# A change to a kernel

A Trainium2 kernel in raw Bass. Each change is traced through the code before it is run; then its result is given, and at the end why.

## The inputs

From the reference program:

~~~python
kernel_name = 'mk_vit_tower_postln_d2_tok_img768_r4_66b065'
~~~

The reference program's inputs, by name, type and shape:

~~~text
x: float32 [32, 3, 84, 84]
L0_tok_conv_w: float32 [192, 3, 16, 16]
L0_tok_conv_b: float32 [192]
L0_tok_pos_table: float32 [1024, 192]
L0_attn_Wq: float32 [192, 48]
L0_attn_Wkv: float32 [192, 384]
L0_attn_Wproj: float32 [192, 192]
L0_attn_bproj: float32 [192]
L0_ffn_Wg: float32 [192, 8]
L0_ffn_W1: float32 [8, 192, 768]
L0_ffn_b1: float32 [8, 768]
L0_ffn_W2: float32 [8, 768, 192]
L0_ffn_b2: float32 [8, 192]
L1_attn_Wq: float32 [192, 384]
L1_attn_Wk: float32 [192, 384]
L1_attn_Wv: float32 [192, 192]
L1_attn_lambda_p: float32 [12, 1, 1]
L1_attn_Wo: float32 [192, 192]
L1_attn_bo: float32 [192]
L1_ffn_Wg: float32 [8, 192]
L1_ffn_bg: float32 [8]
L1_ffn_Wqkv: float32 [576, 192]
L1_ffn_bqkv: float32 [576]
L1_ffn_Wproj: float32 [192, 192]
L1_ffn_bproj: float32 [192]
L1_ffn_A: float32 [8, 16, 192]
L1_ffn_ba: float32 [8, 16]
L1_ffn_Bm: float32 [8, 576, 16]
L1_ffn_bb: float32 [8, 576]
~~~

## The kernel

This version passes the check below. Parts that the changes do not touch are left out, as marked.

~~~python
from contextlib import ExitStack
import concourse.bass as bass
from concourse import mybir
F32 = mybir.dt.float32
F32R = mybir.dt.float32r
BF16 = mybir.dt.bfloat16
I32 = mybir.dt.int32
ALU = mybir.AluOpType
ACT = mybir.ActivationFunctionType
AX = mybir.AxisListType
B, CIN, IMG, PATCH = 32, 3, 84, 16
SIDE = 32
NB = IMG // PATCH
N = NB * NB
T = B * N
C = 192
CA, CB = 128, C - 128
KP = CIN * PATCH * PATCH
KCH = KP // 128
TT = (T + 127) // 128
TP = TT * 128
PAIRS = (TT + 1) // 2
IG = 4
G = B // IG
# ... lines 25 to 27 left out
E, HID = 8, 768
HC = HID // 128
TOPK = 2
PICKS = TOPK * TT
# ... lines 32 to 40 stand in the diff
KV = 2 * C
WC = 256
H1, D1 = 12, 16
# ... lines 44 to 47 left out
MOEC = [("tri", 128), ("every", 128), ("iota128", 128), ("ids", 3 * PICKS), ("thr", THR), ("before", (E + 1) * E), ("over", E),
        ("iota_blk", NBLK), ("spare_row", NBLK)]
EXACT = 3 * 128 + 3 * PICKS
# ... lines 51 to 55 left out
def rows(t):
    return min(128, T - 128 * t)
def view(ap, dims):
    return bass.AP(tensor=ap.tensor, offset=ap.offset, ap=[list(ap.ap[0])] + [list(d) for d in dims])
def build(nc, io):
    with ExitStack() as ctx:
        def sb(name, shape, dt=F32, scope=ctx):
            return scope.enter_context(nc.sbuf_tensor(name, shape, dt))
        def sem(name):
            return ctx.enter_context(nc.semaphore(name))
        ps = ctx.enter_context(nc.psum_tensor("ps", [128, 8, 512], F32))
        consts = sb("consts", [128, sum(w for _, w in CONSTS)])
        w0a, w0b = (sb(n, [r, sum(w for _, w in cols)]) for n, r, cols in (("w0a", 128, W0A), ("w0b", CB + 1, W0B)))
        w1a, w1b = (sb(n, [r, sum(w for _, w in cols)]) for n, r, cols in (("w1a", 128, W1A), ("w1b", 104, W1B)))
        def col(pack, cols, name, r0=0, r1=None):
            at = 0
            for n, width in cols:
                if n == name:
                    return pack[r0:r1 if r1 else pack.shape[0], at:at + width]
# ... lines 75 to 79 left out
        moec = sb("moec", [128, sum(w for _, w in MOEC)])
        moec_h = sb("moec_h", [128, EXACT], BF16)
        tri, every, iota128, ids = (col(moec_h, MOEC[:4], n) for n in ("tri", "every", "iota128", "ids"))
        thresholds, before, over_base = (col(moec, MOEC, n) for n in ("thr", "before", "over"))
        iota_blk, spare_row = (col(moec, MOEC, n) for n in ("iota_blk", "spare_row"))
# ... lines 85 to 88 left out
        b2r = col(w0b, W0B, "b2", 0, E)
# ... lines 90 to 93 left out
        at_a, at_b = (sum(w for _, w in cols[:k]) for cols, k in ((W1A, 5), (W1B, 4)))
# ... lines 95 to 101 left out
        x_tok = sb("x_tok", [128, TT, C])
# ... lines 103 to 107 left out
        xa = sb("xa", [CA, TP])
        xb = sb("xb", [CB + 1, TP])
        xpa = sb("xpa", [CA, 32 * B])
        xpb = sb("xpb", [104, 32 * B])
        gate_w = sb("gate_w", [128, 8, G, E])
        gate_s = sb("gate_s", [128, 6, G])
        gates = sb("gates", [128, G, E])
        gatesT = sb("gatesT", [E, T])
        s0 = view(h_tok[:, 0, 0:1], [[16 * D0, 2], [D0, 16], [1, D0]])
        e0 = view(x_tok[:, 0, 0:1], [[16 * D0, 2], [D0, 16], [1, D0]])
        early = ExitStack()
        k0 = sb("k0", [128, G, H0, 32], scope=early)
        v0 = sb("v0", [128, 4, H0, IG, D0], scope=early)
        q0 = sb("q0", [128, 2, 2, B // 2, N], scope=early)
# ... lines 122 to 126 left out
        pat_lo = sb("pat_lo", [128, 2, CA + T], F32R, scope=early)
        early.close()
        late = ExitStack()
        v_bd = sb("v_bd", [128, B, 3, 64], scope=late)
        p1 = sb("p1", [128, 2, 3, HQ, 32], scope=late)
# ... lines 132 to 141 stand in the diff
        sb("beside_wqk", [128, 2336], scope=late)
        qT = sb("qT", [128, 3, 2, HALF + 8], scope=late)
# ... lines 144 to 151 stand in the diff
            pos = sb("pos", [128, 2, N], scope=first)
            wkv_hi = sb("wkv_hi", [128, 2, KV], F32R, scope=first)
            wkv_lo = sb("wkv_lo", [128, 2, KV], F32R, scope=first)
            warm = sb("warm", [128, 128], scope=first)
            x0_hi = sb("x0_hi", [CA, 32 * B], F32R, scope=first)
            x0_lo = sb("x0_lo", [CA, 32 * B], F32R, scope=first)
            x0_tail = sb("x0_tail", [128, 32 * B], F32R, scope=first)
        over_cmp = sb("over_cmp", [128, E * THR], scope=ffn)
        over_count = sb("over_count", [128, E], scope=ffn)
        over_part = sb("over_part", [128, E + 1, E], scope=ffn)
        over_at = sb("over_at", [128, E + 1], scope=ffn)
        over_to = sb("over_to", [128, E], scope=ffn)
        places = sb("places", [128, 2, TT, E], scope=ffn)
        picked = sb("picked", [128, TOPK, TT, E], scope=ffn)
        pick_at = sb("pick_at", [128, 2, PICKS], scope=ffn)
        pick_mask = sb("pick_mask", [128, TT, E], BF16, scope=ffn)
        slots = sb("slots", [128, 2, PICKS], I32, scope=ffn)
        slot_row = sb("slot_row", [128, PICKS], BF16, scope=ffn)
        in_row = sb("in_row", [128, PICKS, 128], BF16, scope=ffn)
        in_blk = sb("in_blk", [128, PICKS, NBLK], BF16, scope=ffn)
        blk_ids = sb("blk_ids", [128, PICKS, NBLK, 3], BF16, scope=ffn)
        found = sb("found", [128, NBLK, 3], scope=ffn)
        from_at = sb("from_at", [128, NBLK], scope=ffn)
        blk_cmp = sb("blk_cmp", [128, NDYN, E], scope=ffn)
        blk_sum = sb("blk_sum", [128, NDYN], scope=ffn)
        blk_expert = sb("blk_expert", [128, NDYN], I32, scope=ffn)
        unused = sb("unused", [128, NBLK], scope=ffn)
        from_row = sb("from_row", [128, NBLK], I32, scope=ffn)
# ... lines 180 to 189 stand in the diff
        x_lo = sb("x_lo", [CA, T], F32R)
        xt_hi = sb("xt_hi", [128, T], F32R)
        xt_lo = sb("xt_lo", [128, T], F32R)
        v_f = sb("v_f", [128, G, C])
        hw_tok = sb("hw_tok", [128, G, 128])
        p1T = sb("p1T", [128, 2, 3, 128])
        oa = sb("oa", [CA, T])
# ... lines 197 to 201 left out
        w_in = [sem(f"w_in{b}") for b in range(WBUF)]
        rows_out = sem("rows_out")
        gathered = [sem(f"gathered{b}") for b in range(XBUF)]
        scattered = [sem(f"scattered{b}") for b in range(YBUF)]
        y2_in = [sem(f"y2_in{p}") for p in range(PAIRS)]
        out_sent = sem("out_sent")
        pool_set = sem("pool_set")
        vbd_zero = sem("vbd_zero")
# ... lines 210 to 212 left out
        chunk_done, conv_done = sem("chunk_done"), sem("conv_done")
# ... lines 214 to 219 left out
        kv_ready = sem("kv_ready")
# ... lines 221 to 228 left out
        proj_ready = sem("proj_ready")
# ... lines 230 to 233 left out
        x_cast, x_split, x_twice = sem("x_cast"), sem("x_split"), sem("x_twice")
        logits_ready, logits_read = sem("logits_ready"), sem("logits_read")
        shift_ready, gexp_ready, gates_ready = sem("shift_ready"), sem("gexp_ready"), sem("gates_ready")
        gT_ready, gT_done = sem("gT_ready"), sem("gT_done")
        gT_dve = sem("gT_dve")
        picks_ready, ranks_ready = sem("picks_ready"), sem("ranks_ready")
        onehot_ready, ids_ready = sem("onehot_ready"), sem("ids_ready")
        from_ready, to_ready, expert_ready = sem("from_ready"), sem("to_ready"), sem("expert_ready")
# ... lines 242 to 248 stand in the diff
        ch_act, ch_dve = sem("ch_act"), sem("ch_dve")
        v_ready, v_flat, v_placed = sem("v_ready"), sem("v_flat"), sem("v_placed")
        e_scaled = sem("e_scaled")
# ... lines 252 to 256 left out
        def wait(eng, s, value):
            if not isinstance(value, int) or value > 0:
                eng.wait_ge(s, value)
        X_BANK = [6, 7, 0, 1]
        TURN = {2: 0, 3: 1}
        def tok_bank(first, t):
            return ps[0:rows(t), first + t // 2, (t % 2) * C:(t % 2) * C + C]
        def spread(dst, src, j):
            whole = 512 // N
            cut = 512 - whole * N
            if j == 0:
                return [(view(dst[:, 0:1], [[32, whole], [1, N]]), view(src[:, 0:1], [[N, whole], [1, N]])),
                        (dst[:, 32 * whole:32 * whole + cut], src[:, whole * N:512])]
            rest = N - cut
            return [(dst[:, 32 * whole + cut:32 * whole + N], src[:, 0:rest]),
                    (view(dst[:, 32 * (whole + 1):32 * (whole + 1) + 1], [[32, B - whole - 1], [1, N]]),
                     view(src[:, rest:rest + 1], [[N, B - whole - 1], [1, N]]))]
        def dense(x):
            return x.rearrange("p (b n) -> p b n", n=N)
        def unpadded(x):
            return view(x[:, 0:1], [[32, B], [1, N]])
# ... lines 278 to 284 left out
        def images(x, n):
            return view(x[:, 32 * HALF_IMG * n:32 * HALF_IMG * n + 1], [[32, HALF_IMG], [1, N]])
        def tokens(x, n):
            return x[:, HALF * n:HALF * n + HALF].rearrange("p (b t) -> p b t", t=N)
        def adapter_out(g):
            return ps[:, HA_BANK[g], (128 + E) * (g % 3):(128 + E) * (g % 3) + 128 + E]
# ... lines 291 to 300 stand in the diff
            return (q0[rr, par, a, 8 * n:8 * n + 8, :],
                    view(ps[rr, 6 + n, N * par:N * par + 1], [[2 * N, 8], [1, N]]))
        def slotted(x, n):
            return view(x[:, 16 * B * n:16 * B * n + 1], [[32, B // 2], [1, N]])
        def dense_half(x, n):
            return view(x[:, HALF * n:HALF * n + 1], [[N, B // 2], [1, N]])
        def round_of(r):
            return ps[:, r, 0:16 * D0].rearrange("p (k e) -> p k e", e=D0)
        def keys0(g, r0, r1):
            return k0[r0:r1, g, :, 0:D0], ps[r0:r1, 4 + g % 2, 0:C].rearrange("p (h e) -> p h e", e=D0)
# ... lines 311 to 313 left out
        def reorder(h, half):
            pairs = []
            for rr in range(4):
# ... lines 317 to 321 left out
                pairs.append((view(dst, [[16 * N, 2], [2 * N, B // 4], [1, count]]),
                              view(src, [[512, 2], [2 * N, B // 4], [4, count]])))
# ... lines 324 to 331 left out
        def _(sp):
            def load(dst, src, s):
                sp.dma_start(dst, src).then_inc(s, 16)
                return 16
            for k in range(KCH):
                load(pat[:, k, :], io["pat"][128 * k:128 * k + 128, :], patch_in[k])
                if k == 1:
                    load(pos_t[:, :, :], io["pos_t"].rearrange("p (s n) -> p s n", s=2), pos_in)
            load(w0a[:, :], io["w0a"], w0_in)
            load(w0b[:, :], io["w0b"], w0_in)
# ... lines 342 to 362 stand in the diff
                e = sp.value_load(blk_expert[0:1, j - E:j - E + 1], min_val=0, max_val=E - 1)
                load_block(j, e)
            for b in range(YBUF):
                sp.wait_ge(scattered[b], 16 * len(range(b, NBLK, YBUF)))
            for p in range(PAIRS):
                t0, t1 = 2 * p, min(2 * p + 2, TT)
                n = rows(t0)
                for k in range(TOPK):
                    r0 = T * k + 128 * t0
                    load(y2[0:n, t0:t1, k, :], io["y_rows"][r0:r0 + n * (t1 - t0), :].rearrange("(t p) c -> p t c", p=n), y2_in[p])
            for t in range(TT):
                sp.wait_ge(x_ready, 3 * TT + t + 1)
                load(io["out"][128 * t:128 * t + rows(t), :], x_tok[0:rows(t), t, :], out_sent)
            sp.wait_ge(out_sent, 16 * TT)
        @block.gpsimd
        def _(pool):
            count = {}
            def fill(ap, value, s):
                pool.memset(ap, value).then_inc(s, 1)
                count[s] = count.get(s, 0) + 1
                pool.wait_ge(s, count[s])
            fill(xpb[:, :], 0.0, pool_set)
            fill(xpb[CB:CB + 1, :], 1.0, pool_set)
            fill(x0_hi[:, :].bitcast(F32), 0.0, pool_set)
            fill(x0_lo[:, :].bitcast(F32), 0.0, pool_set)
            fill(x0_tail[:, :].bitcast(F32), 0.0, pool_set)
            fill(k0[:, :, :, D0:32], 0.0, pool_set)
            fill(v0[:, :, :, :, :], 0.0, pool_set)
            fill(q0[:, :, :, :, :], 0.0, pool_set)
            fill(a0[:, :, :, :, :, D0:32], 0.0, pool_set)
            fill(o0[:, :], 1.0, pool_set)
            fill(xa[:, T:TP], 0.0, pool_set)
            fill(xb[0:CB, T:TP], 0.0, pool_set)
            fill(mv[:, :, :], 1.0, pool_set)
            fill(neg_half[:, :], -0.5, pool_set)
            fill(xb[CB:CB + 1, :], 1.0, pool_set)
# ... lines 399 to 412 left out
            for r in range(3):
                pool.wait_ge(inv_ready, r + 1)
                wait(pool, a0T_ready, r - 1)
# ... lines 416 to 420 left out
            def rsqrt(layer):
                for pair in range(PAIRS):
                    ts = slice(2 * pair, min(2 * pair + 2, TT))
                    pool.wait_ge(veps_ready, PAIRS * layer + pair + 1)
# ... lines 425 to 431 stand in the diff
            fill(ob[CB:CB + 1, :], 1.0, vbd_zero)
            fill(hwT[:, :], 0.0, vbd_zero)
            fill(lam[:, :, :, :], 1.0, vbd_zero)
            fill(xpa[:, :], 0.0, vbd_zero)
            fill(xpb[0:CB, :], 0.0, vbd_zero)
# ... lines 437 to 442 left out
            def gather(j):
                b = j % XBUF
                if j >= XBUF:
                    pool.wait_ge(xs_turned, j - XBUF + 1)
                pool.indirect_dma_start(xs[:, b, :], None, io["x_rows"], bass.IndirectOffsetOnAxis(from_row[:, j:j + 1], 0)).then_inc(gathered[b], 16)
            def scatter(j):
                b = j % YBUF
                pool.wait_ge(ys_done, j + 1)
                pool.indirect_dma_start(io["y_rows"], bass.IndirectOffsetOnAxis(to_row[:, j:j + 1], 0), ys[:, b, :], None).then_inc(scattered[b], 16)
            pool.wait_ge(rows_out, 16 * PAIRS)
            pool.wait_ge(from_ready, 1)
            for j in range(XBUF):
                gather(j)
            pool.wait_ge(to_ready, 1)
            for j in range(NBLK):
                if j + XBUF < NBLK:
                    gather(j + XBUF)
# ... lines 460 to 466 stand in the diff
            def low_parts(n):
                pool.wait_ge(x_cast, 3 * n + 1)
# ... lines 469 to 475 left out
            def place_values(call, n, first, last):
                pool.wait_ge(v_flat, 4 * call + 2 * n + 2)
                if call:
                    pool.wait_ge(o1_ready, G)
                pool.wait_ge(x_split, 2 * n + 2)
                for k in range(first, last):
                    i, h = k // HQ, k % HQ
                    src = view(v_f[32 * i:32 * i + 32, 4 * n, 16 * h:16 * h + 1], [[C, 4], [64, 3], [1, 16]])
                    dst = view(v_bd[32 * h:32 * h + 32, 4 * n * IG + i, 0, 16 * h:16 * h + 1], [[IG * C, 4], [64, 3], [1, 16]])
                    pool.tensor_copy(dst, src).then_inc(v_placed, 1)
                    pool.wait_ge(v_placed, 32 * call + 16 * n + k + 1)
            def add_sets(g):
# ... lines 488 to 491 left out
                pool.tensor_tensor(p1[:, g % 2, 0:2, :, 0:N], blk[:, :, 0], blk[:, :, 1], ALU.add)
                pool.tensor_tensor(p1[:, g % 2, 2, :, 0:N], blk[:, 0, 2], blk[:, 1, 2], ALU.add).then_inc(p1_ready, 1)
# ... lines 494 to 517 left out
        def _(pe):
            def keep_busy(bank, n, width=128):
                for _ in range(n):
                    pe.matmul(ps[:, bank, 0:width], ident, w1a[:, 0:width] if width > 128 else ident, start=True, stop=True)
            def to_channels(layer, first, tiles):
                for t in tiles:
# ... lines 524 to 535 left out
                    pe.transpose(ps[0:CB, first + 2 + t // 4, at:at + n], x_tok[0:n, t, CA:C], ident[0:n, 0:n]).then_inc(xT_ready, 1)
# ... lines 537 to 541 left out
            for k in range(KCH):
# ... lines 543 to 553 left out
                for n in range(2):
# ... lines 555 to 558 left out
                    if final:
                        mm.then_inc(conv_done, 1)
# ... lines 561 to 567 left out
            def keys_values(g):
# ... lines 569 to 584 left out
                pe.matmul(out, padded(x0_tail, g), wkv_lo[:, 1, :], start=False, stop=True).then_inc(kv_ready, 1)
# ... lines 586 to 594 left out
            def turn_a0(r):
# ... lines 596 to 599 left out
                pe.wait_ge(kv_act, G)
                pe.wait_ge(kv_dve, G)
                wait(pe, a0T_done, r - 1)
# ... lines 603 to 623 left out
            def project0(t):
# ... lines 625 to 628 left out
                mm.then_inc(proj_ready, 1)
# ... lines 630 to 660 left out
            def turn_pair(p):
                if p == 0:
                    keep_busy(1, 2)
                for t in range(2 * p, min(2 * p + 2, TT)):
                    n, at = rows(t), 128 * (t % 2)
                    pe.wait_ge(x_ready, t + 1)
                    pe.transpose(ps[:, X_BANK[p], at:at + n], x_tok[0:n, t, 0:CA], ident[0:n, 0:n])
                    mm = pe.transpose(ps[:, X_BANK[p], 256 + at:256 + at + n], x_tok[0:n, t, CB:C], ident[0:n, 0:n])
                mm.then_inc(x_turned, 1)
                if p < PAIRS - 1:
                    keep_busy(1, 2)
            def logits(p):
                pe.wait_ge(xab_done, p + 1)
                for t in range(2 * p, min(2 * p + 2, TT)):
                    cols = slice(128 * t, 128 * t + 128)
# ... lines 676 to 678 left out
            for p in range(PAIRS):
# ... lines 680 to 682 left out
            logits(PAIRS - 1).then_inc(logits_ready, 1)
            pe.wait_ge(wlate_in, 32)
            keep_busy(3, 3, 384)
            pe.wait_ge(moec_cast, 1)
            pe.wait_ge(picks_ready, 1)
            for t in range(TT - 1):
                pe.matmul(ps[:, 5, E * (t + 1):E * (TT + 1)].rearrange("p (t e) -> p t e", e=E), every, view(pick_mask[:, t, :], [[0, TT - t], [1, E]]),
                          start=(t == 0), stop=False, skip_group_check=True)
            pe.matmul(ps[:, 5, 0:E * (TT - 1)], tri, pick_mask[:, 0:TT - 1, :], start=False, stop=False, skip_group_check=True)
            n = rows(TT - 1)
            pe.matmul(ps[:, 5, E * (TT - 1):E * TT], tri[0:n, :], pick_mask[0:n, TT - 1, :], start=False, stop=False, skip_group_check=True)
            pe.matmul(ps[:, 5, E * TT:E * (TT + 1)], every[0:n, :], pick_mask[0:n, TT - 1, :], start=False, stop=True, skip_group_check=True).then_inc(ranks_ready, 1)
            pe.wait_ge(gates_ready, 1)
            for t in range(TT):
# ... lines 697 to 703 stand in the diff
                n = rows(i % TT)
                mm = pe.matmul(ps[:, 6, 0:3 * NBLK], in_row[0:n, i, :], blk_ids[0:n, i, :, :].rearrange("p b v -> p (b v)"), start=(i == 0), stop=(i == PICKS - 1))
            mm.then_inc(ids_ready, 1)
# ... lines 707 to 744 stand in the diff
            block_in(0)
            for j in range(NBLK):
                if j + 2 < NBLK:
                    turn_rows(j + 2)
# ... lines 749 to 756 stand in the diff
                    out = ps[:, V_BANKS[call][n][(g % 4) // 2], 256 * (g % 2):256 * (g % 2) + C]
                    x, w = terms[k]
                    mm = pe.matmul(out, padded(x, g), w, start=(k == 0 and g % 2 == 0), stop=(k == len(terms) - 1), skip_group_check=True)
                return mm
            def scores(call, g, slots):
                if g >= 2:
                    pe.wait_ge(s1_shifted, G * call + g - 1)
                for bank, slot, row, stack in slots:
                    for i in range(IG):
# ... lines 766 to 768 left out
                        mm = pe.matmul(ps[32 * i:32 * i + 32, 2 * (g % 2) + bank, 4 * N * slot:4 * N * slot + 4 * N],
                                       qT[row:row + 64, stack, g // 4, at:at + 32], keys, start=True, stop=True)
                mm.then_inc(s1_ready, 1)
            def turn(call, g):
                n = G * call + g
# ... lines 774 to 779 left out
            def times_v(call, g):
                n = G * call + g
# ... lines 782 to 793 left out
            def project(call, t, wa, wb):
                pe.wait_ge(o1_done, G * call + last_group(t) + 1)
                if t >= 4 and t % 2 == 0:
                    pe.wait_ge(summed, PAIRS * (1 + call) + t // 2 - 1)
                cols = slice(128 * t, 128 * t + rows(t))
                out = ps[0:rows(t), PROJ_BANKS[t // 2], (t % 2) * C:(t % 2) * C + C]
                pe.matmul(out, oa[:, cols], wa, start=True, stop=False)
                pe.matmul(out, ob[:, cols], wb, start=False, stop=True).then_inc(proj_ready, 1)
            def late_steps(call, slots, wa, wb):
                for step in range(4, G + 3):
                    if step < G + 2:
                        keep_busy(2 * (step % 2), 1, 384)
                    if step < G:
# ... lines 807 to 809 left out
                    if step <= G + 1:
# ... lines 811 to 815 left out
                for t in range(TT):
                    if last_group(t) + 4 > G + 2:
                        project(call, t, wa, wb)
            to_channels(2, 4, range(4))
            pe.wait_ge(wlate_in, 32)
            pe.wait_ge(ch_act, 2)
# ... lines 822 to 828 stand in the diff
                at = (2 * C if kind == "k" else 0) + 128 * stack
                cols, tok = slice(at, at + 128), slice(n * HALF, n * HALF + HALF)
                out = ps[:, QK_BANKS[n][job], 0:HALF]
# ... lines 832 to 884 left out
            adapters(range(4, G)).then_inc(logits_ready, 1)
# ... lines 886 to 944 left out
        def _(act):
# ... lines 946 to 966 left out
            def tail_out(n):
                act.wait_ge(conv_done, n + 1)
# ... lines 969 to 975 left out
            def kv_out(g):
                act.wait_ge(kv_ready, g + 1)
# ... lines 978 to 987 left out
            def exp0(r):
                act.wait_ge(s0_shifted, r + 1)
                wait(act, a0_ready, r - 1)
# ... lines 991 to 1026 left out
            copy(moec_h[:, :], moec[:, 0:EXACT]).then_inc(moec_cast, 1)
            for p in range(PAIRS):
# ... lines 1029 to 1038 left out
            copy(wqk_tail[0:CB, :], wqk1b).then_inc(wqk_cast, 1)
            act.wait_ge(gT_ready, 1)
            copy(gatesT[:, 0:512], ps[0:E, 0, 0:512])
# ... lines 1042 to 1051 stand in the diff
                if first == 4:
                    act.wait_ge(xT_ready, 4)
                else:
# ... lines 1055 to 1080 left out
            def exp_out(call, g):
                act.wait_ge(s1_shifted, G * call + g + 1)
# ... lines 1083 to 1086 left out
            def p1T_out(call, g):
                act.wait_ge(p1T_ready, G * call + g + 1)
                if g >= 2 or call:
                    act.wait_ge(o1_ready, G * call + g - 1)
                copy(p1T[:, g % 2, :, :], ps[:, 4, 0:384]).then_inc(p1T_done, 1)
            def o_out(call, g):
                act.wait_ge(o1_ready, G * call + g + 1)
# ... lines 1094 to 1170 left out
        def _(dve):
# ... lines 1172 to 1179 left out
            for k in range(KCH):
# ... lines 1181 to 1184 left out
                dve.tensor_tensor(lo[:, 0:CA], pat[:, k, 0:CA], hi[:, 0:CA].bitcast(F32), ALU.subtract).then_inc(pat_low, 1)
                dve.tensor_tensor(hi[:, C:WC], pat[:, k, CA:C], hi[:, CA:C].bitcast(F32), ALU.subtract).then_inc(pat_low, 1)
# ... lines 1187 to 1190 left out
                if k == 3:
                    dve.wait_ge(pos_in, 16)
                    for s, m in ((0, CA), (1, CB)):
                        dve.tensor_scalar(pos[0:m, s, :], pos_t[0:m, s, 0:N], pos_t[0:m, s, N:N + 1], None, ALU.add).then_inc(pos_ready, 1)
# ... lines 1195 to 1198 left out
            def x0_out(n):
# ... lines 1200 to 1202 left out
                dve.wait_ge(conv_done, n + 1)
                dve.tensor_tensor(dense0(xpa[:, tok]), dense0(ps[:, n, 0:HALF]), again(CA, 0), ALU.add).then_inc(x0_done, 1)
# ... lines 1205 to 1207 left out
                dve.tensor_tensor(dense0(xpb[0:CB, tok]), dense0(xpb[0:CB, tok]), again(CB, 1), ALU.add).then_inc(tail_summed, 1)
                dve.wait_ge(tail_summed, n + 1)
                dve.tensor_tensor(xpb[0:CB, tok], xpb[0:CB, tok], ps[0:CB, 2 + n, 0:HALF], ALU.add).then_inc(x0_done, 1)
# ... lines 1211 to 1240 left out
            def kv_out(g):
                dve.wait_ge(kv_ready, g + 1)
# ... lines 1243 to 1277 left out
            def stats_of(layer, pair, first, res):
                t0, t1 = 2 * pair, min(2 * pair + 2, TT)
# ... lines 1280 to 1289 left out
                elif layer == 0:
                    dve.wait_ge(proj_ready, t1)
                else:
                    dve.wait_ge(proj_ready, (layer - (layer > 1)) * TT + t1)
                    dve.tensor_tensor(h_tok[0:n, t0:t1, :], ps[0:n, first, 0:(t1 - t0) * C].rearrange("p (t c) -> p t c", c=C),
                                      res[0:n, t0:t1, :], ALU.add).then_inc(summed, 1)
                if layer:
                    dve.wait_ge(summed, PAIRS * (layer - 1) + pair + 1)
# ... lines 1298 to 1303 left out
                dve.tensor_scalar(veps[:, t0:t1], mv[:, t0:t1, 1], EPS, None, ALU.add).then_inc(veps_ready, 1)
            def normalized(layer, pair):
                dve.wait_ge(rstd_ready, PAIRS * layer + pair + 1)
# ... lines 1307 to 1318 left out
            def gating(n, factor, src):
# ... lines 1320 to 1342 left out
                if n == 0:
                    dve.tensor_tensor(pick_mask[:, :, :], W(3), W(4), ALU.add).then_inc(picks_ready, 1)
# ... lines 1345 to 1355 left out
            link(dve.tensor_tensor(over_cmp[:, :].rearrange("p (e m) -> p e m", m=THR), over(totals, THR), view(thresholds, [[0, E], [1, THR]]), ALU.is_gt))
            link(dve.tensor_reduce(over_count[:, :], over_cmp[:, :].rearrange("p (e m) -> p e m", m=THR), AX.X, ALU.add))
            link(dve.tensor_tensor(over_part[:, :, :], view(over_count[:, :], [[0, E + 1], [1, E]]), before.rearrange("p (i n) -> p i n", i=E + 1), ALU.mult))
            link(dve.tensor_reduce(over_at[:, :], over_part[:, :, :], AX.X, ALU.add))
            link(dve.scalar_tensor_tensor(over_to[:, :], over_at[:, 0:E], 128.0, over_base, ALU.mult, ALU.add))
            link(dve.scalar_tensor_tensor(places[:, 0], rank, 128.0, view(over_to[:, :], [[0, TT], [1, E]]), ALU.is_ge, ALU.mult))
            link(dve.tensor_tensor(places[:, 1], rank, places[:, 0], ALU.add))
            link(dve.tensor_tensor(picked[:, :, :, :], hot, view(places[:, 1, 0, 0:1], [[0, TOPK], [1, TT * E]]).rearrange("p k (t e) -> p k t e", e=E), ALU.mult))
            link(dve.tensor_reduce(pick_at[:, 0, :].rearrange("p (k t) -> p k t", k=TOPK), picked[:, :, :, :], AX.X, ALU.add))
            first_e = gate_s[:, 2:4, 0:TT]
            link(dve.scalar_tensor_tensor(slots[:, 0, :].rearrange("p (k t) -> p k t", k=TOPK), first_e, 128.0,
                                          pick_at[:, 0, :].rearrange("p (k t) -> p k t", k=TOPK), ALU.mult, ALU.add))
            link(dve.tensor_scalar(slots[:, 1, :], slots[:, 0, :], 7, None, ALU.arith_shift_right))
            link(dve.scalar_tensor_tensor(slot_row[:, :], slots[:, 1, :], -128.0, slots[:, 0, :], ALU.mult, ALU.add))
            link(dve.tensor_tensor(in_blk[:, :, :], over(slots[:, 1, :], NBLK), view(iota_blk, [[0, PICKS], [1, NBLK]]), ALU.is_equal))
            dve.tensor_tensor(blk_ids[:, :, :, :], over(in_blk[:, :, :], 3), view(ids, [[3, PICKS], [0, NBLK], [1, 3]]), ALU.mult)
            for k in range(TOPK):
                part = slice(TT * k, TT * k + TT)
                dve.tensor_tensor(in_row[:, part, :], over(slot_row[:, part], 128), view(iota128, [[0, TT], [1, 128]]), ALU.is_equal).then_inc(onehot_ready, 1)
            link(dve.tensor_tensor(picked[:, :, :, :], hot, view(gates[:, 0, 0:1], [[0, TOPK], [1, TT * E]]).rearrange("p k (t e) -> p k t e", e=E), ALU.mult))
            dve.tensor_reduce(pick_at[:, 1, :].rearrange("p (k t) -> p k t", k=TOPK), picked[:, :, :, :], AX.X, ALU.add)
            dve.wait_ge(ids_ready, 1)
            link(dve.tensor_copy(found[:, :, :], ps[:, 6, 0:3 * NBLK].rearrange("p (b v) -> p b v", v=3)))
            link(dve.scalar_tensor_tensor(from_at[:, :], found[:, :, 0], -1.0, found[:, :, 1], ALU.add, ALU.add))
            dve.tensor_scalar(from_row[:, :], from_at[:, :], 0.0, None, ALU.max).then_inc(from_ready, 1)
            link(dve.scalar_tensor_tensor(unused[:, :], found[:, :, 0], 0.0, spare_row, ALU.is_equal, ALU.mult))
            link(dve.tensor_tensor(unused[:, :], unused[:, :], found[:, :, 0], ALU.add))
            dve.scalar_tensor_tensor(to_row[:, :], unused[:, :], -1.0, found[:, :, 2], ALU.add, ALU.add).then_inc(to_ready, 1)
# ... lines 1384 to 1413 stand in the diff
                dve.tensor_tensor(k_bd[:, stack, :, n * HALF:n * HALF + HALF], view(src, [[0, HQ], [1, HALF]]),
                                  over(head_mask1[:, :], HALF), ALU.mult).then_inc(qk_dve, 1)
            dve.wait_ge(qk_ready, 1)
# ... lines 1417 to 1421 left out
            for out, in_ in spread(xpb[0:CB], ps[0:CB, 7, :], 1):
                ins = dve.tensor_copy(out, in_)
            ins.then_inc(ch_dve, 1)
# ... lines 1425 to 1431 stand in the diff
                def shift(g):
                    n = G * call + g
                    dve.wait_ge(s1_ready, n + 1)
                    first = 2 * (g % 2)
                    if two_sets:
                        parts = [(0, 24, view(ps[:, first, 0:1], [[512, 2], [N, 12], [1, N]]))]
                    else:
                        parts = [(0, 8, view(ps[:, first, 0:1], [[N, 8], [1, N]])), (8, 12, view(ps[:, first + 1, 0:1], [[N, 4], [1, N]]))]
# ... lines 1440 to 1450 left out
                def norm(g):
                    n = G * call + g
# ... lines 1453 to 1456 left out
                    link(dve.tensor_reduce(total, e, AX.X, ALU.add))
# ... lines 1458 to 1462 left out
                    else:
                        dve.wait_ge(p1T_ready, n - 1)
                        dve.tensor_tensor(view(p[:, 0, 0, 0:1], [[256, 2], [32, HQ], [1, N]]),
# ... lines 1466 to 1497 left out
def kernel(**inputs):
# ... lines 1499 to 1513 left out
    def pack(rows, cols, parts):
        out = np.zeros((rows, sum(w for _, w in cols)), np.float32)
        c = 0
        for name, width in cols:
            for r, v in parts[name]:
                out[r:r + v.shape[0], c:c + width] = v
            c += width
        return out
    wq0 = np.zeros((C, 2, 2, 32), np.float32)
    wq0[:, :, :, :D0] = a["L0_attn_Wq"].reshape(C, 1, 2, D0)
    wp0 = np.zeros((4, 32, 2, C), np.float32)
    wp0[:, :D0] = a["L0_attn_Wproj"].reshape(2, 4, D0, C).transpose(1, 2, 0, 3)
    wp0[0, D0, 0] = a["L0_attn_bproj"]
    full = {
        "wkv0": a["L0_attn_Wkv"], "wq0": wq0.reshape(C, 128), "wg0": a["L0_ffn_Wg"],
        "wq1": stacked(a["L1_attn_Wq"]), "wk1": stacked(a["L1_attn_Wk"]), "wv1": a["L1_attn_Wv"],
        "wo1": a["L1_attn_Wo"], "wg2": a["L1_ffn_Wg"].T, "wa2": a["L1_ffn_A"].reshape(E * R, C).T,
        "wqkv": cut(a["L1_ffn_Wqkv"].T), "wp2": a["L1_ffn_Wproj"].T,
    }
    bias = {"wo1": a["L1_attn_bo"], "wg2": a["L1_ffn_bg"], "wa2": a["L1_ffn_ba"].reshape(-1),
            "wqkv": cut(a["L1_ffn_bqkv"]), "wp2": a["L1_ffn_bproj"]}
    top = {k: [(0, v[:CA])] for k, v in full.items()}
    low = {k: [(0, v[CA:])] + ([(CB, bias[k][None])] if k in bias else []) for k, v in full.items()}
    top["wp0"] = [(0, wp0.reshape(128, 2 * C))]
    top["lam"] = [(0, np.broadcast_to(a["L1_attn_lambda_p"].reshape(1, H1), (128, H1)))]
    top["wbm"] = [(0, cut(a["L1_ffn_Bm"].transpose(0, 2, 1).reshape(E * R, 3 * C)))]
    low["b2"] = [(0, a["L0_ffn_b2"])]
    low["wqkv"].append((96, cut(a["L1_ffn_bb"])))
    consts = {
        "ident": [(0, np.eye(128))],
        "mask1": [(0, row[:, None] % 64 // D1 == np.arange(HQ)[None, :])],
        "iota8": [(0, np.tile(np.arange(E) - E, (128, 1)))],
    }
    everywhere = lambda v: [(0, np.broadcast_to(np.asarray(v, np.float32).reshape(1, -1), (128, np.size(v))))]
    e_of, blk = np.arange(E), np.arange(NBLK)
    first_id = np.concatenate([T * k + 128 * np.arange(TT) for k in range(TOPK)])
    moec = {
        "tri": [(0, row[:, None] < row[None, :])], "every": [(0, np.ones((128, 128)))],
        "iota128": everywhere(row), "thr": everywhere(128 * np.arange(1, THR + 1)),
        "before": everywhere(e_of[None, :] < np.arange(E + 1)[:, None]),
        "over": everywhere(128 * (E - 1 - e_of)), "iota_blk": everywhere(blk - E),
        "ids": [(0, np.stack([np.broadcast_to(row[:, None] + 1, (128, PICKS)), np.broadcast_to(first_id % T, (128, PICKS)),
                              np.broadcast_to(first_id, (128, PICKS))], axis=-1).reshape(128, -1))],
# ... lines 1557 to 1564 stand in the diff
        pos_t[s, :m, :N], pos_t[s, :m, N] = pos.T[part], a["L0_tok_conv_b"][part]
    arrays = {
        "pat": np.concatenate([a["L0_tok_conv_w"].reshape(C, KP).T, x.transpose(1, 3, 5, 0, 2, 4).reshape(KP, T)], axis=1),
        "pos_t": pos_t.transpose(1, 0, 2).reshape(128, 2 * (N + 1)),
# ... lines 1569 to 1575 stand in the diff
    for name, v in arrays.items():
        feed[f"in_{name}"] = np.ascontiguousarray(v)
        io[name] = nc.dram_tensor(f"in_{name}", v.shape, F32, kind="ExternalInput").ap()
    io["x_rows"] = nc.dram_tensor("x_rows", (T, C), F32).ap()
    io["y_rows"] = nc.dram_tensor("y_rows", (TOPK * T + 128 * NBLK, C), F32).ap()
    io["out"] = nc.dram_tensor("out", (T, C), F32, kind="ExternalOutput").ap()
    build(nc, io)
    r = run(nc, [feed], core_ids=[0])
    return r.results[0]["out"].reshape(B, N, C)
~~~

## The check

Each version is built for the chip and then run in the instruction-level simulator with its race detector on. The run must end, and the outputs must be finite and agree with the reference within bounds. A version can fail by a data race, a semaphore race, a deadlock, NaN or inf, wrong values, a read of memory that it has not written, or a refusal by the build. The simulator fills memory that was never written with NaN and refuses most reads of bytes that still belong to an earlier tile.

## Change 1, to the kernel above

~~~diff
--- before.py
+++ after.py
@@ -32,9 +32,11 @@
 NBLK = (TOPK * T - E) // 128 + E
 NDYN = NBLK - E
 THR = (T - 1) // 128
-WBUF, XBUF, YBUF = 4, 4, 3
-TAILR = 80
-WCOLS = HID + HC * C
+WBUF, XBUF, YBUF = 7, 4, 3
+TAIL_AT, OUT_AT = HID, HID + HID // 2
+B1_AT = OUT_AT + HC * C
+WCOLS = B1_AT + 16
+HALF_HC = HC // 2
 H0, D0 = 8, 24
 HG0 = H0 // 2
 CH = HG0 * D0
@@ -132,10 +134,12 @@
         ob = sb("ob", [CB + 1, T], scope=late)
         hwT = sb("hwT", [128, 32 * B], scope=late)
         with ExitStack() as moe:
-            sb("below_wqk", [128, 2624], scope=moe)
+            w1t_low = sb("w1t_low", [128, 1, WCOLS], scope=moe)
+            sb("below_wqk", [128, 2624 - WCOLS], scope=moe)
             wqk_hi = sb("wqk_hi", [128, 4 * C], F32R, scope=moe)
             wqk_lo = sb("wqk_lo", [128, 4 * C], F32R, scope=moe)
             wqk_tail = sb("wqk_tail", [128, 4 * C], F32R, scope=moe)
+            w1t_mid = sb("w1t_mid", [128, 1, WCOLS], scope=moe)
         s1 = sb("s1", [128, 2, 24, N], scope=late)
         e1 = sb("e1", [128, 2, 24, N], scope=late)
         st1 = sb("st1", [128, 2, 4, 24], scope=late)
@@ -144,8 +148,7 @@
         late.close()
         sb("region_one", [128, 16120])
         ffn = ExitStack()
-        w1t = sb("w1t", [128, WBUF, WCOLS], scope=ffn)
-        w1u = sb("w1u", [TAILR, WBUF, HID], scope=ffn)
+        w1t = sb("w1t", [128, 4, WCOLS], scope=ffn)
         with ExitStack() as first:
             pat = sb("pat", [128, KCH, C + T], scope=first)
             pos_t = sb("pos_t", [128, 2, N + 1], scope=first)
@@ -180,10 +183,11 @@
         to_row = sb("to_row", [128, NBLK], I32, scope=ffn)
         xs = sb("xs", [128, XBUF, C], scope=ffn)
         xga = sb("xga", [CA, 2, 128], scope=ffn)
-        xgb = sb("xgb", [CB + 1, 2, 128], scope=ffn)
+        xgb = sb("xgb", [128, 2, 128], scope=ffn)
         hid = sb("hid", [128, 2, HID], scope=ffn)
         ys = sb("ys", [128, YBUF, C], scope=ffn)
         y2 = sb("y2", [128, TT, TOPK, C], scope=ffn)
+        w1t_top = sb("w1t_top", [128, 1, WCOLS], scope=ffn)
         ffn.close()
         k_bd = sb("k_bd", [128, 3, HQ, T])
         x_hi = sb("x_hi", [CA, T], F32R)
@@ -242,7 +246,8 @@
         moec_cast, x_turned, xab_done = sem("moec_cast"), sem("x_turned"), sem("xab_done")
         xs_turned, xg_done = sem("xs_turned"), sem("xg_done")
         z_ready, hid_done = sem("z_ready"), sem("hid_done")
-        y_ready, ys_done, b2_done = sem("y_ready"), sem("ys_done"), sem("b2_done")
+        y_ready, ys_done = sem("y_ready"), sem("ys_done")
+        b2_ready, b2_done = sem("b2_ready"), sem("b2_done")
         y2_half = sem("y2_half")
         wqk_cast, wqk_split = sem("wqk_cast"), sem("wqk_split")
         lam_ready = sem("lam_ready")
@@ -291,10 +296,12 @@
         def z_bank(j):
             return 2 * (j % 2)
         XT_BANK, Y_BANK = [4, 5], [6, 7]
-        B2_AFTER = {1 + p: p for p in range(PAIRS)}
-        def y_uses(j):
-            return j + sum(b < j for b in B2_AFTER)
-        Y_ENDS = {y_uses(j): (ys_done, j + 1) for j in range(NBLK)} | {y_uses(j) + 1: (b2_done, p + 1) for j, p in B2_AFTER.items()}
+        BIAS_BANK = [0, 1, 2, 7]
+        def weights(j):
+            b = j % WBUF
+            return w1t[:, b, :] if b < 4 else [w1t_mid, w1t_top, w1t_low][b - 4][:, 0, :]
+        def hidden_out(j, k):
+            return ps[:, z_bank(j) + k // HALF_HC, 128 * (k % HALF_HC):128 * (k % HALF_HC) + 128]
         def queries_out(quad, n):
             par, a = quad // 2, quad % 2
             rr = slice(32 * quad, 32 * quad + 32)
@@ -342,21 +349,24 @@
             load(consts[:, :], io["consts"], const_in)
             load(moec[:, :], io["moec"], moec_in)
             def load_block(j, e):
-                b = j % WBUF
                 if j >= WBUF:
-                    sp.wait_ge(y_ready, y_uses(j - WBUF) + 1)
-                load(w1t[:, b, :], io["wt"][e], w_in[b])
-                load(w1u[:, b, :], io["wu"][e], w_in[b])
-            for j in range(WBUF):
+                    sp.wait_ge(y_ready, j - WBUF + 1)
+                load(weights(j), io["wt"][e], w_in[j % WBUF])
+            for j in range(4):
                 load_block(j, j)
             load(w1a[:, :], io["w1a"], wlate_in)
             load(w1b[:, :], io["w1b"], wlate_in)
+            sp.wait_ge(conv_done, 2)
+            load_block(4, 4)
+            sp.wait_ge(kv_ready, G)
+            load_block(5, 5)
             for p in range(PAIRS):
                 t0, t1 = 2 * p, min(2 * p + 2, TT)
                 sp.wait_ge(x_ready, t1)
                 n = rows(t0)
                 load(io["x_rows"][128 * t0:128 * t0 + n * (t1 - t0), :].rearrange("(t p) c -> p t c", p=n), x_tok[0:n, t0:t1, :], rows_out)
-            for j in range(WBUF, E):
+            sp.wait_ge(proj_ready, TT)
+            for j in range(6, E):
                 load_block(j, j)
             sp.wait_ge(expert_ready, 1)
             for j in range(E, NBLK):
@@ -425,7 +435,6 @@
                     pool.tensor_tensor(rstd[:, ts], veps[:, ts], neg_half[:, ts], ALU.pow).then_inc(rstd_ready, 1)
                     pool.wait_ge(rstd_ready, PAIRS * layer + pair + 1)
             rsqrt(0)
-            fill(xgb[CB:CB + 1, :, :], 1.0, vbd_zero)
             pool.wait_ge(proj_ready, TT)
             fill(v_bd[:, :, :, :], 0.0, vbd_zero)
             fill(p1[:, :, :, :, N:32], 0.0, vbd_zero)
@@ -460,7 +469,7 @@
                 scatter(j)
                 if j == 3:
                     split_wqk()
-            pool.wait_ge(y_ready, y_uses(NBLK - 1) + 1)
+            pool.wait_ge(y_ready, NBLK)
             fill(qT[:, :, :, HALF:HALF + 8], 0.0, vbd_zero)
             fill(xt_lo[CB:128, :].bitcast(F32), 0.0, vbd_zero)
             rsqrt(1)
@@ -697,7 +706,15 @@
                 n = rows(t)
                 mm = pe.transpose(ps[0:E, t // 4, 128 * (t % 4):128 * (t % 4) + n], gates[0:n, t, :], ident[0:n, 0:n])
             mm.then_inc(gT_ready, 1)
-            keep_busy(3, 5, 384)
+            def bias_out(p):
+                for t in range(2 * p, min(2 * p + 2, TT)):
+                    mm = pe.matmul(ps[0:rows(t), BIAS_BANK[p], C * (t % 2):C * (t % 2) + C], gatesT[:, 128 * t:128 * t + rows(t)], b2r,
+                                   start=(t % 2 == 0), stop=True, skip_group_check=True)
+                mm.then_inc(b2_ready, 1)
+            keep_busy(3, 1, 384)
+            pe.wait_ge(gT_done, 1)
+            for p in range(PAIRS):
+                bias_out(p)
             for i in range(PICKS):
                 if i % TT == 0:
                     pe.wait_ge(onehot_ready, i // TT + 1)
@@ -707,38 +724,34 @@
             keep_busy(3, 4, 384)
             def turn_rows(j):
                 pe.wait_ge(gathered[j % XBUF], 16 * (j // XBUF + 1))
-                wait(pe, xg_done, 2 * (j - 1))
+                wait(pe, xg_done, 3 * (j - 1))
                 bank = XT_BANK[j % 2]
                 pe.transpose(ps[:, bank, 0:128], xs[:, j % XBUF, 0:CA], ident)
                 pe.transpose(ps[0:CB, bank, 128:256], xs[:, j % XBUF, CA:C], ident).then_inc(xs_turned, 1)
             def block_in(j):
-                b = j % WBUF
-                pe.wait_ge(xg_done, 2 * (j + 1))
-                pe.wait_ge(w_in[b], 32 * (j // WBUF + 1))
-                if j == 0:
-                    pe.wait_ge(gT_done, 1)
+                w = weights(j)
+                pe.wait_ge(xg_done, 3 * (j + 1))
+                pe.wait_ge(w_in[j % WBUF], 16 * (j // WBUF + 1))
+                if j < 2:
+                    pe.wait_ge(b2_done, PAIRS)
                 wait(pe, hid_done, j - 1)
                 for k in range(HC):
-                    out = ps[:, z_bank(j) + k // 4, 128 * (k % 4):128 * (k % 4) + 128]
-                    pe.matmul(out, w1t[:, b, 128 * k:128 * k + 128], xga[:, j % 2, :], start=True, stop=False)
-                    mm = pe.matmul(out, w1u[0:CB + 1, b, 128 * k:128 * k + 128], xgb[:, j % 2, :], start=False, stop=True)
+                    pe.matmul(hidden_out(j, k), w[:, 128 * k:128 * k + 128], xga[:, j % 2, :],
+                              start=(k % HALF_HC == 0), stop=False, skip_group_check=True)
+                for k in range(HALF_HC):
+                    tail = slice(TAIL_AT + 128 * k, TAIL_AT + 128 * k + 128)
+                    pe.matmul(hidden_out(j, k), w[0:CB, tail], xgb[0:CB, j % 2, :], start=False, stop=True, skip_group_check=True)
+                    mm = pe.matmul(hidden_out(j, HALF_HC + k), w[CB:128, tail], xgb[CB:128, j % 2, :], start=False, stop=True, skip_group_check=True)
                 mm.then_inc(z_ready, 1)
             def block_out(j):
-                b, use = j % WBUF, y_uses(j)
+                w = weights(j)
                 pe.wait_ge(hid_done, j + 1)
                 if j == 0:
                     pe.wait_ge(from_ready, 1)
-                if use >= 2:
-                    pe.wait_ge(*Y_ENDS[use - 2])
+                wait(pe, ys_done, j - 1)
                 for k in range(HC):
-                    mm = pe.matmul(ps[:, Y_BANK[use % 2], 0:C], hid[:, j % 2, 128 * k:128 * k + 128], w1t[:, b, HID + C * k:HID + C * k + C],
+                    mm = pe.matmul(ps[:, Y_BANK[j % 2], 0:C], hid[:, j % 2, 128 * k:128 * k + 128], w[:, OUT_AT + C * k:OUT_AT + C * k + C],
                                    start=(k == 0), stop=(k == HC - 1))
-                mm.then_inc(y_ready, 1)
-            def bias_out(p, use):
-                pe.wait_ge(*Y_ENDS[use - 2])
-                for t in range(2 * p, min(2 * p + 2, TT)):
-                    mm = pe.matmul(ps[0:rows(t), Y_BANK[use % 2], C * (t % 2):C * (t % 2) + C], gatesT[:, 128 * t:128 * t + rows(t)], b2r,
-                                   start=(t % 2 == 0), stop=True, skip_group_check=True)
                 mm.then_inc(y_ready, 1)
             turn_rows(0)
             turn_rows(1)
@@ -749,8 +762,6 @@
                 if j + 1 < NBLK:
                     block_in(j + 1)
                 block_out(j)
-                if j in B2_AFTER:
-                    bias_out(B2_AFTER[j], y_uses(j) + 1)
             keep_busy(2, 10, 384)
             def values(call, n, terms, k):
                 for g in range(4 * n, 4 * n + 4):
@@ -822,7 +833,7 @@
             first_v = [(xpa, wv1a), (xpb[0:CB + 1], wv1b)]
             values(0, 0, first_v, 0)
             values(0, 0, first_v, 1).then_inc(v_ready, 1)
-            pe.wait_ge(vbd_zero, 10)
+            pe.wait_ge(vbd_zero, 9)
             pe.wait_ge(wqk_split, 2)
             def split_job(n, job):
                 kind, stack = QK_ORDER[job]
@@ -1042,10 +1053,10 @@
             copy(gatesT[:, 512:T], ps[0:E, 1, 0:T - 512]).then_inc(gT_done, 1)
             for j in range(NBLK):
                 act.wait_ge(z_ready, j + 1)
-                if j >= 2:
-                    act.wait_ge(y_ready, y_uses(j - 2) + 1)
-                z = view(ps[:, z_bank(j), 0:1], [[1, HID]])
-                act.activation(hid[:, j % 2, :], z, ACT.Relu).then_inc(hid_done, 1)
+                wait(act, y_ready, j - 1)
+                for k in range(HC):
+                    ins = act.activation(hid[:, j % 2, 128 * k:128 * k + 128], hidden_out(j, k), ACT.Relu, bias=weights(j)[:, B1_AT + k:B1_AT + k + 1])
+                ins.then_inc(hid_done, 1)
             act.wait_ge(wlate_in, 32)
             act.activation(lam_exp[:, :], lam_raw[:, :], ACT.Exp).then_inc(lam_ready, 1)
             def channels_out_half(first, last):
@@ -1384,30 +1395,31 @@
             link(dve.tensor_tensor(blk_cmp[:, :, :], view(over_at[:, 1:E + 1], [[0, NDYN], [1, E]]), over(iota_blk[:, E:NBLK], E), ALU.is_le))
             link(dve.tensor_reduce(blk_sum[:, :], blk_cmp[:, :, :], AX.X, ALU.add))
             dve.tensor_scalar(blk_expert[:, :], blk_sum[:, :], float(E - 1), None, ALU.min).then_inc(expert_ready, 1)
-            dve.wait_ge(vbd_zero, 1)
+            def add_expert_biases(p):
+                t0, t1 = 2 * p, min(2 * p + 2, TT)
+                n = rows(t0)
+                dve.wait_ge(b2_ready, p + 1)
+                dve.tensor_tensor(x_tok[0:n, t0:t1, :], ps[0:n, BIAS_BANK[p], 0:(t1 - t0) * C].rearrange("p (t c) -> p t c", c=C),
+                                  x_tok[0:n, t0:t1, :], ALU.add).then_inc(b2_done, 1)
+            dve.wait_ge(rows_out, 16 * PAIRS)
+            for p in range(PAIRS):
+                add_expert_biases(p)
             def turned(j):
                 dve.wait_ge(xs_turned, j + 1)
                 wait(dve, z_ready, j - 1)
                 bank = XT_BANK[j % 2]
                 dve.tensor_copy(xga[:, j % 2, :], ps[:, bank, 0:128]).then_inc(xg_done, 1)
-                dve.tensor_copy(xgb[0:CB, j % 2, :], ps[0:CB, bank, 128:256]).then_inc(xg_done, 1)
+                for r0 in (0, CB):
+                    dve.tensor_copy(xgb[r0:r0 + CB, j % 2, :], ps[0:CB, bank, 128:256]).then_inc(xg_done, 1)
             turned(0)
             turned(1)
             for j in range(NBLK):
                 if j + 2 < NBLK:
                     turned(j + 2)
-                use = y_uses(j)
-                dve.wait_ge(y_ready, use + 1)
+                dve.wait_ge(y_ready, j + 1)
                 if j >= YBUF:
                     dve.wait_ge(scattered[j % YBUF], 16 * (j // YBUF))
-                dve.tensor_copy(ys[:, j % YBUF, :], ps[:, Y_BANK[use % 2], 0:C]).then_inc(ys_done, 1)
-                if j in B2_AFTER:
-                    p = B2_AFTER[j]
-                    t0, t1 = 2 * p, min(2 * p + 2, TT)
-                    n = rows(t0)
-                    dve.wait_ge(y_ready, use + 2)
-                    dve.tensor_tensor(x_tok[0:n, t0:t1, :], ps[0:n, Y_BANK[(use + 1) % 2], 0:(t1 - t0) * C].rearrange("p (t c) -> p t c", c=C),
-                                      x_tok[0:n, t0:t1, :], ALU.add).then_inc(b2_done, 1)
+                dve.tensor_copy(ys[:, j % YBUF, :], ps[:, Y_BANK[j % 2], 0:C]).then_inc(ys_done, 1)
             layernorm(1, [0, 1, 2, 3], x_tok)
             def keys_out(bank, stack, n):
                 src = ps[:, bank, 0:HALF]
@@ -1425,7 +1437,7 @@
             dve.wait_ge(qk_ready, 5)
             keys_out(QK_BANKS[0][4], 2, 0)
             dve.wait_ge(lam_ready, 1)
-            dve.wait_ge(vbd_zero, 9)
+            dve.wait_ge(vbd_zero, 5)
             for bank, slot, h in ((0, 1, 0), (1, 1, 4), (1, 2, 8)):
                 link(dve.tensor_scalar(lam[:, bank, slot, :], lam_exp[:, h:h + HQ], -1.0, None, ALU.mult))
             def attention(call, two_sets):
@@ -1557,8 +1569,10 @@
         "spare_row": [(0, TOPK * T + 1 + 128 * blk[None, :] + row[:, None])],
     }
     w1, w2 = a["L0_ffn_W1"], a["L0_ffn_W2"]
-    wt = np.concatenate([w1[:, :CA], w2.reshape(E, HC, 128, C).transpose(0, 2, 1, 3).reshape(E, 128, HC * C)], axis=2)
-    wu = np.concatenate([w1[:, CA:], a["L0_ffn_b1"][:, None], np.zeros((E, TAILR - CB - 1, HID), np.float32)], axis=1)
+    tails = w1[:, CA:].reshape(E, CB, 2, HID // 2).transpose(0, 2, 1, 3).reshape(E, 128, HID // 2)
+    b1 = a["L0_ffn_b1"].reshape(E, HC, 128).transpose(0, 2, 1)
+    wt = np.concatenate([w1[:, :CA], tails, w2.reshape(E, HC, 128, C).transpose(0, 2, 1, 3).reshape(E, 128, HC * C), b1,
+                         np.zeros((E, 128, WCOLS - B1_AT - HC), np.float32)], axis=2)
     pos_t = np.zeros((2, 128, N + 1), np.float32)
     for s, part in ((0, slice(0, CA)), (1, slice(CA, C))):
         m = part.stop - part.start
@@ -1569,7 +1583,7 @@
         "consts": pack(128, CONSTS, consts),
         "w0a": pack(128, W0A, top), "w0b": pack(CB + 1, W0B, low),
         "w1a": pack(128, W1A, top), "w1b": pack(104, W1B, low),
-        "moec": pack(128, MOEC, moec), "wt": wt, "wu": wu,
+        "moec": pack(128, MOEC, moec), "wt": wt,
     }
     nc = bacc.Bacc("TRN2", target_bir_lowering=False, num_devices=1)
     io, feed = {}, {}
~~~

### Trace

1. Hunks in order.
 - Constants: `WBUF` 7, `TAIL_AT`=768, `OUT_AT`=1152, `B1_AT`=2304, `WCOLS`=2320.
 - Late scope: new `w1t_low`, shorter `below_wqk`, new `w1t_mid`.
 - FFN scope: `w1t` has 4 slots, `w1u` is gone, `xgb` has 128 rows, `w1t_top` is added.
 - Semaphore `b2_ready`; helpers `BIAS_BANK`, `weights`, `hidden_out`.
 - SP: one load per block and new waits before blocks 4, 5 and 6.
 - Pool: the ones fill of `xgb` is gone; `y_ready` target is `NBLK`.
 - PE: `bias_out` moves ahead of the ids matmuls; `block_in` and `block_out` are rewritten; `vbd_zero` 9.
 - ACT: six biased Relus per block.
 - DVE: biases are added early, three copies per block, `vbd_zero` 5.
 - Host: `wt` repacked, `wu` removed.

2. Sizes: N=25, T=800, TT=7, PAIRS=4, HC=6, NBLK=20. `late` in fp32 columns: `v_bd` 0..6144, `p1` ..6912, `ob` ..7712, `hwT` ..8736. `w1t_low` is 8736..11056 and the pad ends at 11360. The three `wqk` tensors end at 13664 and `w1t_mid` at 15984, below `region_one` at 16120. `s1`, `e1`, `st1` end at 11328, `beside_wqk` at 13664, `qT` at 16112. So `w1t_mid` lies under `qT`, and `w1t_low` under `s1`/`e1`; the `wqk` tensors keep their place, clear of both.

3. FFN scope: `w1t` is now 9280 where `w1t`+`w1u` were 10752. `first` adds about 10790 (`pat` 5952, `pos_t` 52, `pos` 50, `wkv` 1536, `warm` 128, `x0` 3072), ending near 20070 against 21542. The FFN tensors through `y2` add about 8256, and `w1t_top` ends near 19856. The scope peak falls, so space is no concern.

4. Can block 4 overwrite live bytes? SP has `sp.wait_ge(conv_done, 2)`. `w1t_mid` is 13664..15984, at the tail of `early`, where `pat_lo` is allocated last. The convolution matmuls are complete at `conv_done` 2. Lines 122 to 126 are left out, so the exact neighbours are not visible. If the early scope fits `region_one`, `pat_lo` starts no later than 14264.

5. Can block 5 overwrite live bytes? `w1t_top` starts near 8256 inside `first`, over the end of `x0_hi` and over `x0_lo` and `x0_tail`. The last matmul of `keys_values` reads `x0_tail` and increments `kv_ready`; SP waits for G=8. The Trainium skill's TensorE page says matmuls complete in program order, so all eight groups have finished reading.

6. Block 6 goes to `w1t_low` after `sp.wait_ge(proj_ready, TT)`. Pool uses the same condition before filling `v_bd` over early tensors. The `x_rows` stores come before this wait on SP, so the gathers do not depend on block 6. Block 7 uses slot 0 and waits `y_ready` ≥ 1. Block 0's output needs no later load, so no cycle forms.

7. Reuse of late memory: blocks 4, 11, 18 use `w1t_mid`; 5, 12, 19 use `w1t_top`; 6, 13 use `w1t_low`. Pool fills `qT` and `xt_lo` after `y_ready` 20. `s1` is written after `layernorm(1, ...)` on DVE, which follows its wait for `y_ready` 20. Both are after the last weight read.

8. The move of FFN tensors by 1472 columns changes what the post-FFN tensors cover. `xt_lo` is 12000..12800, now over `xs`, `xga`, `xgb` and the start of `hid`. At `y_ready` 20 the last gather, transposes and hidden reads are all done. `to_row` near 11436 falls in `xt_hi`; that tensor is filled from normalised tokens, which need `y2`, which SP loads after every `scattered`. `y2` is 14904..17592, over `hw_tok`, `p1T`, `oa`. Those are attention or adapter outputs, after DVE's in-order `layernorm(1, ...)`. Lines 197 to 201 are left out.

9. Weight loads: one DMA per block, PE waits `16 * (j // WBUF + 1)`. Blocks 0, 7, 14 wait 16, 32, 48 on `w_in[0]`. Block 7's load starts after `y_ready` 1, when the first DMA has landed, so increments do not mix.

10. Hidden layer in PSUM: `hidden_out` gives banks z and z+1, columns 0, 128, 256. `start` is true for k=0 and k=3. By the PSUM page, that clears the bank's bits on all written quadrants; k=1,2 and 4,5 then overwrite. The tails find bits set and add. Could two row tiles collide? Rows 0..63 always write bank z and rows 64..127 always bank z+1, so different row tiles never target one bank. The preceding k=5 matmul uses all rows, overlapping the upper tail's rows.

11. Layout of weights: `tails` puts hidden 0..383 in rows 0..63 and 384..767 in rows 64..127, matching k and `HALF_HC + k`. `b1` is [E,128,6] at column 2304. Widths are 768+384+1152+6+10=2320. Correct columns, and columns 2310..2319 are never read.

12. `xgb`: both halves are copied from `ps[0:CB, bank, 128:256]`, legal with 64 partitions starting at 0 or 64. The ones row is no longer read, since K is 64. Counts: 3 per block; `turn_rows(2)` waits 3, `turn_rows(19)` 54, `block_in(19)` 60. DVE rewrites a slot after `wait(dve, z_ready, j - 1)`.

13. ACT: block j waits `z_ready` j+1, and `y_ready` j-1 frees the hidden slot. The bias weights landed before PE began the block. SP reloads them after `y_ready`, which follows `hid_done`. `hid_done` sits on the last of six FIFO activations. PE reuses a z bank after `hid_done` j-1.

14. Bias banks 0, 1, 2, 7: banks 0 and 1 held the gate transposes, which ACT has read by `gT_done`. Bank 7 held token transposes consumed before the logits. Bank 2 belonged to layer-0 work before `gates_ready`, though its logits use, if any, is left out; gates follow that read. `block_in(0)` and `(1)` wait `b2_done` 4, which protects banks 0, 1, 2 and also 7 before `block_out(1)`.

15. Could DVE change `x_tok` while SP stores it? `dve.wait_ge(rows_out, 16 * PAIRS)` closes that. `bias_out` precedes the ids matmuls on PE, while DVE adds after its ids work, so neither waits on the other backwards. Pair 3 uses 32 rows on both sides. For odd t, `start=False` meets bits cleared by even t.

16. Y banks: `block_out(j)` waits `ys_done` j-1, the evacuation of j-2. Bank 6's ids are read before `from_ready`, awaited at j=0.

17. `vbd_zero`: visible fills are `v_bd` 1, `p1` 2, `ob` 3, `hwT` 4, `lam` 5, `xpa` 6, `xpb` 7, `qT` 8, `xt_lo` 9. PE's 9 is complete. DVE's 5 covers `lam`; its earlier `qk_ready` wait already follows PE's wait for 9.

18. No fault is established. The riskiest access is the early load into `w1t_mid` and `w1t_top` over convolution and key/value operands; `sp.wait_ge(conv_done, 2)` and `sp.wait_ge(kv_ready, G)` close it on the printed lines. Unprinted early tensors leave some doubt, as do the left-out lines after `oa`. The forecast is a pass.

Verdict before the run: it passes the check (chance of passing: 82 in 100).

### Result

The version failed with a data race.

~~~text
RaceCondition: Single-core race (core 0)
WRITE(x_hi) without proper synchronization with prior op READ(pick_at) which is DVE instruction #276, but this WRITE is only synchronized with DVE instructions through #275.
Prior Instruction I-3715 : DVE TensorScalarPtr wait:S[y2_in3]>=32 out=[dt.float32@h_tok_set+1152:[[1344, 32], [1, 192]]] in=[dt.float32@y2_set+2304:[[2688, 32], [1, 192]], dt.float32@pick_at_set+20:[[28, 32], [1, 1]], dt.float32@x_tok_set+1152:[[1344, 32], [1, 192]]] op0=AluOpType.mult reverse0=False op1=AluOpType.add reverse1=False apply_transpose=False is_tensor_scalar_addr=False is_scalar_tensor_tensor=True is_tensor_tensor_scan=False negate_second_output=False  update:S[y2_half]++1
Current Instruction I-2993 : ACT Activation wait:S[ch_act]>=2 out=[dt.float32r@x_hi_set:[[800, 128], [1, 400]]] in=[dt.float32@xpa_set:[[1024, 128], [32, 16], [1, 25]], 0, 1, 0] func=ActivationFunctionType.Copy  update:S[x_cast]++1
~~~

## Trying a fix

ACT instruction I-2993 writes `x_hi` columns 0 to 399; nothing orders it after DVE #276, the tile-6 combine reading `pick_at`+20. `ffn` now starts with 9280 columns instead of 10752. The small tensors then put `pick_at` at about 9649..9677, under `x_hi` at 9600..10400. Before, it lay near 11121, in the second half of `x_lo`. The first `x_hi` half needs tiles 0 to 3 only, so its copy can run before the last pair's combine. Removing `w1u` set this off. A repair that moves `pick_at` must give it bytes whose next writer follows every combine. Beside `y2` it lies at 14872..14900, under `hw_tok`, likely written only after the attention that follows `layernorm(1, ...)`. `y2` and `w1t_top` then keep their places. Other small printed `ffn` tensors have their last reads before the combines.

~~~diff
--- before.py
+++ after.py
@@ -167,5 +167,4 @@
         places = sb("places", [128, 2, TT, E], scope=ffn)
         picked = sb("picked", [128, TOPK, TT, E], scope=ffn)
-        pick_at = sb("pick_at", [128, 2, PICKS], scope=ffn)
         pick_mask = sb("pick_mask", [128, TT, E], BF16, scope=ffn)
         slots = sb("slots", [128, 2, PICKS], I32, scope=ffn)
@@ -187,4 +186,5 @@
         hid = sb("hid", [128, 2, HID], scope=ffn)
         ys = sb("ys", [128, YBUF, C], scope=ffn)
+        pick_at = sb("pick_at", [128, 2, PICKS], scope=ffn)
         y2 = sb("y2", [128, TT, TOPK, C], scope=ffn)
         w1t_top = sb("w1t_top", [128, 1, WCOLS], scope=ffn)
~~~

The gates leave the bytes of `x_hi`, and the later writer of `hw_tok` should follow DVE's last combine. Tensors between the two places move down 32 columns, while the scope total and all semaphore counts stay the same. `ys` overlaps `v_f` a little more, but every scatter precedes the `y2` loads. The doubt is in the left-out lines after `oa`, whose tensors, if any, may cover the tail of `y2` and hold a second race of this kind. Chance of passing: 80 in 100.

The patched version passed the check.

The run confirms that moving `pick_at` beside `y2` removes the reported race, with no wait added; it was not run on a chip. The patch cures the fault and keeps the whole change. That `hw_tok` is written only after `layernorm(1, ...)` rests on left-out lines, as the "likely" says. Another place to mend is an allocation outside the reused scopes, at about 28 more columns per partition.

## Why change 1 failed

The rule is in the code: memory reused after `ffn.close()` needs its last reader ordered before the next writer. Before the change, `pick_at` lay in `x_lo` columns 728..756, which hold second-half tokens. Their writer likely had to follow pair 3's transposes, hence the combine.

A chip is exposed too: engines run independently, by the Trainium skill's architecture page, so a late combine could use an activation as its gate. That timing was not run.

The trace in hindsight. Step 8 went wrong. It noticed that the FFN tensors moved by 1472 columns, then tested `xt_lo`, `to_row` and `y2` but never placed `pick_at`, which DVE still reads as the combine's scalar. Its argument for `to_row`, "filled from normalised tokens, which need `y2`", holds, because the scatters end before any `y2` load. It would not carry over to `pick_at`: it does not show that all combines are over.

The offset could be had from the printed widths: `k_bd` ends at 9600 with `HQ` = 4, which follows from `lam_exp[:, h:h + HQ]` with h = 0, 4, 8. The gate value is visibly formed in `pick_at[:, 1, :]` from `gates`, though the lines of its consumer are left out. Step 3 likewise treated the shrunken scope as a space question alone. Step 18 named the early weight loads as the riskiest access; the patched version keeps them and their waits as they were, and it passed.

To carry over. When a change resizes, adds or removes a buffer in a reused scope, recompute where each tensor behind it falls against the tensors allocated after the scope closes. For each tensor, check that its last access is ordered before the first later write to its bytes; where that writer works in halves, check the half that covers those bytes.
